# Two-layer graph network over a dense 4096-node adjacency with layer norms

A Trainium2 kernel in raw Bass, and a series of changes to it. Each change is traced through the code, then its result is given.

The kernel streams the 4096 by 4096 adjacency three times in 8 panels of 512 columns or rows, through a ring of 8 SBUF slots filled by the sync queue. In pass 1 and pass 2 the tensor engine accumulates each panel in PSUM bank 0 or 1 by panel parity, while the layer work of the previous panel runs between its slots in banks 2 to 6. Pass 3 transposes row blocks, forms two products per panel, applies small matrix layers and a merge, and stores the normalised rows from `z` by DMA on the ACT queue. In the passes, order between engines comes from counting semaphores, most with thresholds written in the panel number, and `Steps` gives the Vector and Pool engines a counter for their own dependent instructions. Work named with `r` belongs to panel `r` but is issued during panel `r + 1`, or after the loop for the last panel.

## The inputs

The reference program's inputs, by name, type and shape:

~~~text
x: float32 [4096, 128]
adj: float32 [4096, 4096]
L0_gnn_W_in1: float32 [128, 256]
L0_gnn_b_in1: float32 [256]
L0_gnn_W_out1: float32 [256, 256]
L0_gnn_b_out1: float32 [256]
L0_gnn_W_self1: float32 [128, 256]
L0_gnn_b_self1: float32 [256]
L0_gnn_g1: float32 [256]
L0_gnn_be1: float32 [256]
L0_gnn_W_in2: float32 [256, 128]
L0_gnn_b_in2: float32 [128]
L0_gnn_W_out2: float32 [128, 128]
L0_gnn_b_out2: float32 [128]
L0_gnn_W_self2: float32 [256, 128]
L0_gnn_b_self2: float32 [128]
L0_gnn_g2: float32 [128]
L0_gnn_be2: float32 [128]
L1_gnn_x2: float32 [4096, 128]
L1_gnn_eps1: float32 [1]
L1_gnn_eps2: float32 [1]
L1_gnn_W1: float32 [3, 128, 128]
L1_gnn_b1: float32 [3, 128]
L1_gnn_W2: float32 [3, 128, 128]
L1_gnn_b2: float32 [3, 128]
L1_gnn_Wm: float32 [128, 256]
L1_gnn_bm: float32 [128]
~~~

## The kernel

This version passes the check below. Parts that the changes do not touch are left out, as marked.

~~~python
from contextlib import ExitStack
from types import SimpleNamespace
import concourse.bass as bass
from concourse import mybir
FP32 = mybir.dt.float32
F32R = mybir.dt.float32r
I32 = mybir.dt.int32
I8 = mybir.dt.int8
U8 = mybir.dt.uint8
ALU = mybir.AluOpType
ACT = mybir.ActivationFunctionType
AX = mybir.AxisListType
N = 4096
D = 128
H = 256
P = 128
PANEL = 512
PANELS = N // PANEL
SLOTS = 8
BLK = PANEL // P
CHUNKS = N // P
SLOTW = BLK * PANEL
THRESH = 1e-06
EPS = 1e-08
LN_EPS = 1e-05
BIG = 2.0 ** -7
CS_LIMIT = 0.99 * BIG / THRESH
RSQRT_SEED = float(0x5F3759DF)
ACT_ZERO_SLOTS = (0, 2, 4, 6, 7)
DVE_ZERO_SLOTS = tuple(q for q in range(SLOTS) if q not in ACT_ZERO_SLOTS)
class Steps:
    def __init__(self, eng, sem):
        self.eng, self.sem, self.base, self.n = eng, sem, 0, 0
    def did(self, ins):
        ins.then_inc(self.sem, 1)
        self.n += 1
    def settle(self):
        self.eng.wait_ge(self.sem, self.base + self.n)
    def enter(self, base):
        self.base, self.n = base, 0
def panel_loop(eng, steps, per_panel, body):
    body(0, 0)
    before = steps.n if steps else 0
    assert not steps or steps.base == 0
    with eng.Fori(0, (PANELS - 2) // 2) as pair:
        for k in range(2):
# ... lines 47 to 49 left out
            body(p, (1 + k) % 2)
            assert not steps or steps.n == per_panel, (steps.n, per_panel)
    if steps:
        steps.enter(before + (PANELS - 2) * per_panel)
    body(PANELS - 1, (PANELS - 1) % 2)
def gnn_program(nc, x, adj, W_in1, b_in1, W_out1, b_out1, W_self1, b_self1, g1, be1,
# ... lines 56 to 58 left out
    with ctx:
        def sb(name, shape, dt=FP32, where=ctx):
            return where.enter_context(nc.sbuf_tensor(name, shape, dt))
        def sem(name):
            return ctx.enter_context(nc.semaphore(name))
        masked_dram = nc.dram_tensor("masked_adj", [N, N], FP32, kind="Internal").ap()
        cs_dram = nc.dram_tensor("column_sums", [N], FP32, kind="Internal").ap()
# ... lines 66 to 124 left out
        ps = ctx.enter_context(nc.psum_tensor("ps", [P, 8, PANEL], FP32))
# ... lines 126 to 138 left out
        SMALL, T = 2, (3, 4, 5, 6)
        def T2(i):
            return ps[:, T[i], :]
# ... lines 142 to 155 left out
        def pass1_sems(tag):
            names = ("slot_pe", "slot_act", "slot_dve", "folded", "sums_out", "edge_ready", "u_done", "xp_used",
                     "u_copied", "xt_copied", "p12_done", "t1_ready", "z_ready", "stats_ready", "normed",
                     "h_ready", "ht_done", "ht_copied", "w2_done", "v_done", "dve_step", "pool_step")
            return SimpleNamespace(**{n: sem(f"{n}_{tag}") for n in names})
        S1 = pass1_sems("a")
        S1.loaded, S1.xp_in = loaded, xp_in
        SG = pass1_sems("g")
# ... lines 164 to 195 left out
        relu_done = sem("relu_done")
        merged = sem("merged")
        z3_ready = sem("z3_ready")
        stats3 = sem("stats3")
        normed3 = sem("normed3")
        stored = sem("stored")
        dve_step3 = sem("dve_step3")
        rows_of = x.rearrange("(k p) d -> p k d", p=P)
# ... lines 204 to 206 left out
        def column_panel(src, p, q):
            return src.rearrange("(q b r) c -> r q b c", b=BLK, r=P)[:, q, :, bass.ds(p * PANEL, PANEL)]
        def row_panel(p, q):
            return adj[:, q * PANEL:(q + 1) * PANEL].rearrange("(k r) c -> r k c", r=P)[:, bass.ds(p * BLK, BLK), :]
        def blocks(t, p):
            return t[:, bass.ds(p * BLK, BLK)]
        def blocks3(t, p):
            return t[:, bass.ds(p * BLK, BLK), :]
        def one_block(t, p, b):
            return t[:, bass.ds(p * BLK + b, 1), :].rearrange("p o d -> p (o d)")
        def slot_view(q):
            return ring[:, q, :].rearrange("p (b c) -> p b c", b=BLK)
        def sp_pass1(sp, S, src, first_from):
            def panel(p, par):
                for q in range(SLOTS):
                    if first_from is not None and isinstance(p, int) and p == 0:
                        if q >= SLOTS - 2:
                            sp.wait_ge(setup_done, 1)
                    elif not (isinstance(p, int) and p == 0):
                        sp.wait_ge(S.slot_pe, p * SLOTS + (q + 1 - SLOTS))
                        sp.wait_ge(S.slot_act, p * SLOTS + (q + 1 - SLOTS))
                        sp.wait_ge(S.slot_dve, p * SLOTS + (q + 1 - SLOTS))
                    sp.dma_start(slot_view(q), column_panel(src, p, q)).then_inc(S.loaded[q], 16)
                    if q == 2:
                        sp.dma_start(xp[:, par], blocks3(rows_of, p)).then_inc(S.xp_in[par], 16)
            panel_loop(sp, None, 0, panel)
        def sp_pass2(sp, src):
            def panel(p, par):
                for q in range(SLOTS):
                    if isinstance(p, int) and p == 0:
                        sp.wait_ge(S1.slot_pe, (PANELS - 1) * SLOTS + q + 1)
                        sp.wait_ge(S1.slot_act, (PANELS - 1) * SLOTS + q + 1)
                        sp.wait_ge(S1.slot_dve, (PANELS - 1) * SLOTS + q + 1)
                    else:
                        sp.wait_ge(hi2, p * (2 * SLOTS) + (2 * q + 2 - 2 * SLOTS))
                        sp.wait_ge(lo2, p * (2 * SLOTS) + (2 * q + 2 - 2 * SLOTS))
                    sp.dma_start(slot_view(q), column_panel(src, p, q)).then_inc(loaded[q], 16)
                if isinstance(p, int) and p < 2:
                    sp.wait_ge(S1.xp_used, PANELS - 1 + p)
                else:
                    sp.wait_ge(S1.xp_used, PANELS)
                sp.dma_start(xp[:, par], blocks3(rows_of, p)).then_inc(xp_in[par], 16)
            panel_loop(sp, None, 0, panel)
        def sp_x2(sp, p):
            sp.wait_ge(self_used, p + 1)
            sp.dma_start(self2[:, BLK * p:BLK * p + BLK, :], x2_rows[:, BLK * p:BLK * p + BLK, :]).then_inc(x2_in[p], 16)
        def sp_pass3(sp):
            def panel(p, par):
                for q in range(SLOTS):
                    if isinstance(p, int) and p == 0:
                        sp.wait_ge(hi2, (PANELS - 1) * 2 * SLOTS + 2 * q + 2)
                        sp.wait_ge(lo2, (PANELS - 1) * 2 * SLOTS + 2 * q + 2)
                    else:
                        sp.wait_ge(tr_done, p * CHUNKS + (BLK * (q + 1) - CHUNKS))
                    sp.dma_start(slot_view(q), row_panel(p, q)).then_inc(loaded[q], 16)
                if isinstance(p, int) and p == 0:
                    for k in range(PANELS):
                        sp_x2(sp, k)
            panel_loop(sp, None, 0, panel)
        def pe_pass1(pe, S):
            def stage_sums(r):
                pe.wait_ge(S.folded, r + 1)
                for b in range(BLK):
                    last = pe.matmul(ps[:, SMALL, b:b + 1], accf[:, b * P:(b + 1) * P], ones[:, 0:1],
                                     start=True, stop=True)
                last.then_inc(S.sums_out, 1)
            def stage_own(r, par):
                pe.wait_ge(S.edge_ready, r + 1)
                pe.wait_ge(S.xp_in[par], xp_count(r, par))
                for b in range(BLK):
                    last = pe.matmul(ps[:, par, b * P:(b + 1) * P], xp[:, par, b, :], diag[:, b, :],
                                     start=False, stop=True, skip_group_check=True)
                last.then_inc(S.u_done, 1)
                for b in range(BLK):
                    last = pe.transpose(ps[:, T[0], b * P:(b + 1) * P], xp[:, par, b, :], ident[:, :])
                last.then_inc(S.xp_used, 1)
            def stage_layer1(r):
                pe.wait_ge(S.u_copied, r + 1)
                pe.wait_ge(S.xt_copied, r + 1)
                if isinstance(r, int) and r == PANELS - 1:
                    pe.wait_ge(S.v_done, r)
                else:
                    pe.wait_ge(S.slot_dve, r * SLOTS + (SLOTS + 2))
                for b in range(BLK):
                    pe.matmul(ps[:, T[b], 0:H], uts[:, b * P:(b + 1) * P], wA[:, 0, :], start=True, stop=True)
                    pe.matmul(ps[:, T[b], H:2 * H], xts[:, b * P:(b + 1) * P], wA[:, 1, :],
                              start=True, stop=True).then_inc(S.p12_done, 1)
            def stage_hT(r):
                pe.wait_ge(S.h_ready, r + 1)
                for c in range(2):
                    for b in range(BLK):
                        last = pe.transpose(ps[:, T[c], b * P:(b + 1) * P], z[:, b, c * P:(c + 1) * P], ident[:, :])
                    last.then_inc(S.ht_done, 1)
            def stage_layer2(r):
                pe.wait_ge(S.ht_copied, r * 2 + 2)
                for b in range(BLK):
                    for c in range(2):
                        last = pe.matmul(ps[:, T[2 + b // 2], (b % 2) * H:(b % 2) * H + H],
                                         hT[:, c, b * P:(b + 1) * P], wB[:, c, :], start=(c == 0), stop=(c == 1))
                last.then_inc(S.w2_done, 1)
            def panel(p, par):
                after = {}
                if not (isinstance(p, int) and p == 0):
                    r, rp = p - 1, 1 - par
                    after = {0: lambda: stage_sums(r), 1: lambda: stage_own(r, rp), 2: lambda: stage_layer1(r),
                             4: lambda: stage_hT(r), 6: lambda: stage_layer2(r)}
                for q in range(SLOTS):
                    pe.wait_ge(S.loaded[q], (p + 1) * 16)
                    for b in range(BLK):
                        k = BLK * q + b
                        last = pe.matmul(ps[:, par, :], xs[:, k, :], ring[:, q, b * PANEL:(b + 1) * PANEL],
                                         start=(k == 0), stop=False, skip_group_check=True)
                    last.then_inc(S.slot_pe, 1)
                    if q in after:
                        after[q]()
            panel_loop(pe, None, 0, panel)
            r = PANELS - 1
            stage_sums(r)
            stage_own(r, 1)
            stage_layer1(r)
            stage_hT(r)
            stage_layer2(r)
        def xp_count(r, par):
            if isinstance(r, int):
                return 16 * (r // 2 + 1)
            return (r - par) * 8 + 16
        def act_pass1(act, S, detect):
            def count_slot(p, q):
                act.wait_ge(S.loaded[q], (p + 1) * 16)
                col = p * SLOTS + q
                if detect:
                    if not (isinstance(p, int) and p == 0 and q == 0):
                        act.wait_ge(S.slot_act, p * SLOTS + q)
                    ins = act.activation(junk_a[:, :], ring[:, q, :], ACT.Sign, bias=nbig[:, :],
# ... lines 341 to 344 left out
                    ins.then_inc(S.slot_act, 1)
                else:
                    act.sem_inc(S.slot_act, 1)
            def copies(r, rp):
                act.wait_ge(S.u_done, r + 1)
                act.activation(uts[:, :], ps[:, rp, :], ACT.Copy).then_inc(S.u_copied, 1)
                act.wait_ge(S.xp_used, r + 1)
                act.activation(xts[:, :], T2(0), ACT.Copy).then_inc(S.xt_copied, 1)
            def normalise(r):
                act.wait_ge(S.stats_ready, r + 1)
                for b in range(BLK):
                    last = act.activation(z[:, b, :], z[:, b, :], ACT.Identity, scale=ln[:, 3, b:b + 1],
                                          bias=ln[:, 4, b:b + 1])
                last.then_inc(S.normed, 1)
            def relus(r):
                for c in range(2):
                    act.wait_ge(S.ht_done, r * 2 + (c + 1))
                    act.activation(hT[:, c, :], T2(c), ACT.Relu).then_inc(S.ht_copied, 1)
            def panel(p, par):
                post = not (isinstance(p, int) and p == 0)
                for q in range(SLOTS):
                    count_slot(p, q)
                    if post and q == 1:
                        copies(p - 1, 1 - par)
                    if post and q == 3:
                        normalise(p - 1)
                    if post and q == 5:
                        relus(p - 1)
            panel_loop(act, None, 0, panel)
            r = PANELS - 1
            copies(r, 1)
            normalise(r)
            relus(r)
        def pool_pass1(pool, S):
            steps = Steps(pool, S.pool_step)
            def post(r, rp):
                pool.wait_ge(S.edge_ready, r + 1)
                steps.did(pool.tensor_tensor(t1[:, :, :], bw1B[:, :].unsqueeze(1).to_broadcast([P, BLK, H]),
                                             st[:, rp, 2, :].unsqueeze(2).to_broadcast([P, BLK, H]), ALU.mult))
                steps.settle()
                pool.tensor_tensor(t1[:, :, :], t1[:, :, :], bs1B[:, :].unsqueeze(1).to_broadcast([P, BLK, H]),
                                   ALU.add).then_inc(S.t1_ready, 1)
                pool.wait_ge(S.normed, r + 1)
                steps.did(pool.tensor_tensor(z[:, :, :], z[:, :, :],
                                             g1B[:, :].unsqueeze(1).to_broadcast([P, BLK, H]), ALU.mult))
                steps.settle()
                pool.tensor_tensor(z[:, :, :], z[:, :, :], be1B[:, :].unsqueeze(1).to_broadcast([P, BLK, H]),
                                   ALU.add).then_inc(S.h_ready, 1)
            def panel(p, par):
                if not (isinstance(p, int) and p == 0):
                    post(p - 1, 1 - par)
            panel_loop(pool, steps, 2, panel)
            post(PANELS - 1, 1)
        def rsqrt_steps(steps, dve):
            v, half, y, t = ln[:, 0, :], ln[:, 1, :], ln[:, 3, :], ln[:, 2, :]
# ... lines 400 to 413 left out
        def ln_stats(steps, dve, rows):
            for b in range(BLK):
                steps.did(dve.bn_stats(bnst[:, b, :], rows(b)))
            steps.settle()
            dve.memset(spare[:, :], 0.0)
            for b in range(BLK):
                steps.did(dve.bn_aggr(mv[:, b, :], bnst[:, b, :]))
            steps.settle()
            return rsqrt_steps(steps, dve)
        def dve_pass1(dve, S, detect, per_panel):
            steps = Steps(dve, S.dve_step)
            def slot(p, q):
                dve.wait_ge(S.loaded[q], (p + 1) * 16)
                if detect and q in DVE_ZERO_SLOTS:
                    if not (isinstance(p, int) and p == 0 and q <= 1):
                        dve.wait_ge(S.slot_dve, p * SLOTS + (q if q > 1 else 0))
                    dve.tensor_scalar(junk_d[:, :], ring[:, q, :], 0.0, None, ALU.is_equal, ALU.add,
                                      accum_out=nz[:, bass.ds(p * SLOTS + q, 1)])
                if q == 1:
                    if not (isinstance(p, int) and p == 0):
                        dve.wait_ge(S.folded, p)
                    dve.tensor_tensor(acc[:, :], ring[:, 0, :], ring[:, 1, :], ALU.add).then_inc(S.slot_dve, 2)
                elif q > 1:
                    dve.wait_ge(S.slot_dve, p * SLOTS + q)
                    dve.tensor_tensor(acc[:, :], acc[:, :], ring[:, q, :], ALU.add).then_inc(S.slot_dve, 1)
            def fold(p):
                dve.wait_ge(S.slot_dve, p * SLOTS + SLOTS)
                steps.did(dve.tensor_tensor(acc[:, 0:2 * PANEL], acc[:, 0:2 * PANEL], acc[:, 2 * PANEL:], ALU.add))
                steps.settle()
                dve.tensor_tensor(accf[:, :], acc[:, 0:PANEL], acc[:, PANEL:2 * PANEL], ALU.add).then_inc(S.folded, 1)
            def edge(r, rp):
                cs, e, w = ps[:, SMALL, 0:BLK], ed, st[:, rp]
                dve.wait_ge(S.sums_out, r + 1)
                if detect:
                    steps.did(dve.tensor_copy(blocks(cs_all, r), cs))
                    steps.did(dve.tensor_scalar(e[:, 0, :], cs, EPS, None, ALU.add))
                else:
                    steps.did(dve.tensor_scalar(e[:, 1, :], cs, 0.0, None, ALU.add))
                    steps.did(dve.tensor_scalar(e[:, 0, :], blocks(cs_all, r), EPS, None, ALU.add))
# ... lines 453 to 459 left out
                    steps.did(dve.tensor_scalar(diag[:, b, :], ident[:, :], w[:, 1, b:b + 1], None, ALU.mult))
                steps.settle()
                steps.did(dve.tensor_scalar(e[:, 0, :], e[:, 3, :], EPS, None, ALU.add))
                steps.settle()
                steps.did(dve.reciprocal(e[:, 4, :], e[:, 0, :]))
                steps.settle()
                steps.did(dve.tensor_tensor(e[:, 5, :], e[:, 4, :], e[:, 2, :], ALU.mult))
                steps.settle()
                steps.did(dve.tensor_tensor(e[:, 1, :], e[:, 1, :], e[:, 5, :], ALU.mult))
                steps.did(dve.tensor_tensor(e[:, 3, :], e[:, 3, :], e[:, 5, :], ALU.mult))
                steps.settle()
                steps.did(dve.tensor_tensor(w[:, 0, :], e[:, 1, :], w[:, 1, :], ALU.add))
                steps.did(dve.tensor_tensor(w[:, 2, :], e[:, 3, :], w[:, 1, :], ALU.add))
                steps.settle()
                dve.tensor_copy(blocks(s_all, r), w[:, 0, :]).then_inc(S.edge_ready, 1)
            def layer1(r, rp):
                dve.wait_ge(S.t1_ready, r + 1)
                for b in range(BLK):
                    dve.wait_ge(S.p12_done, r * BLK + (b + 1))
                    steps.did(dve.scalar_tensor_tensor(z[:, b, :], ps[:, T[b], 0:H], st[:, rp, 0, b:b + 1],
                                                       t1[:, b, :], ALU.mult, ALU.add))
                steps.settle()
                for b in range(BLK):
                    ins = dve.tensor_tensor(z[:, b, :], z[:, b, :], ps[:, T[b], H:2 * H], ALU.add)
                    steps.did(ins)
                steps.settle()
                dve.sem_inc(S.z_ready, 1)
                ln_stats(steps, dve, lambda b: z[:, b, :]).then_inc(S.stats_ready, 1)
            def layer2(r, rp):
                dve.wait_ge(S.w2_done, r + 1)
                v, t = z[:, :, 0:D], z[:, :, D:2 * D]
                for g in range(2):
                    res = T2(2 + g).rearrange("p (b n) -> p b n", b=2)
                    steps.did(dve.tensor_tensor(v[:, 2 * g:2 * g + 2, :], res[:, :, 0:D],
                                                bb2B[:, :].unsqueeze(1).to_broadcast([P, 2, D]), ALU.add))
# ... lines 495 to 505 left out
                steps.settle()
                dve.sem_inc(S.v_done, 1)
            def panel(p, par):
                post = not (isinstance(p, int) and p == 0)
                if post:
                    r, rp = p - 1, 1 - par
                for q in range(SLOTS):
                    slot(p, q)
                    if post and q == 1:
                        edge(r, rp)
                    if post and q == 3:
                        layer1(r, rp)
                if post:
                    dve.wait_ge(S.sums_out, p)
                fold(p)
                if post:
                    layer2(r, rp)
# ... lines 523 to 528 left out
        def general_gate(eng, gate):
            eng.drain().then_inc(gate, 1)
            eng.wait_ge(gate, 5)
# ... lines 532 to 547 left out
        def dve_general(dve):
# ... lines 549 to 552 left out
            with dve.Fori(0, PANELS) as p:
# ... lines 554 to 559 left out
                for q in range(SLOTS):
                    dve.wait_ge(gen_in, p * (16 * SLOTS) + 16 * (q + 1))
                    for b in range(BLK):
# ... lines 563 to 566 left out
                        steps.settle()
                    dve.sem_inc(gen_masked, 1)
                assert steps.n == per
            dve_pass1(dve, SG, False, PER_DVE1G)
            general_gate(dve, gen_leave)
        def pe_general(pe):
            general_gate(pe, gen_enter)
            pe.transpose(ps[0:CHUNKS, T[0], 0:P], cs_all[:, :], ident[:, :]).then_inc(gen_cs_t, 1)
            pe_pass1(pe, SG)
            general_gate(pe, gen_leave)
        def act_general(act):
            general_gate(act, gen_enter)
            act.wait_ge(gen_cs_t, 1)
            act.activation(crow[:, :], ps[0:CHUNKS, T[0], 0:P], ACT.Copy).then_inc(gen_cs_row, 1)
            act_pass1(act, SG, False)
            general_gate(act, gen_leave)
        def pool_general(pool):
            general_gate(pool, gen_enter)
            pool_pass1(pool, SG)
            general_gate(pool, gen_leave)
        def general(eng, path):
            eng.wait_ge(flag_ready, 1)
            flag = eng.value_load(flag_i[0:1, 0:1], min_val=0, max_val=1)
            with eng.If(flag > 0):
                path(eng)
        PER_DVE1, PER_DVE1G, PER_DVE2, PER_DVE3 = 59, 59, 54, 26
        HALF = SLOTW // 2
        def half_of(t, h):
            k = h % 4
            return t[:, 2 * k:2 * k + 2, :].rearrange("p a n -> p (a n)")
        def split_waits(eng, p, h):
            if isinstance(p, int) and p == 0:
                if h >= 4:
                    eng.wait_ge(used2, h - 3)
            else:
                eng.wait_ge(used2, p * (2 * SLOTS) + (h - 3))
        def act_pass2(act):
            act.wait_ge(S1.v_done, PANELS)
            def half(p, h):
                if h % 2 == 0:
                    act.wait_ge(loaded[h // 2], (p + (PANELS + 1)) * 16)
                split_waits(act, p, h)
                act.activation(half_of(mh, h), ring[:, h // 2, (h % 2) * HALF:(h % 2 + 1) * HALF],
                               ACT.Copy).then_inc(hi2, 1)
            def post_a(r, rp):
                act.wait_ge(used2, r * (2 * SLOTS) + 2 * SLOTS)
                act.activation(uts[:, :], ps[:, rp, :], ACT.Copy).then_inc(y_copied, 1)
            def norm(r, which, dst):
                act.wait_ge(stats2, r * 2 + (which + 1))
                for b in range(BLK):
                    last = act.activation(dst(b), z[:, b, 0:D], ACT.Identity, scale=ln[:, 3, b:b + 1],
                                          bias=ln[:, 4, b:b + 1])
                last.then_inc(normed2, 1)
            def panel(p, par):
                post = not (isinstance(p, int) and p == 0)
                for h in range(2 * SLOTS):
                    half(p, h)
                    if post and h == 1:
                        post_a(p - 1, 1 - par)
                    if post and h == 7:
                        norm(p - 1, 0, lambda b: z[:, b, D:2 * D])
                    if post and h == 13:
                        norm(p - 1, 1, lambda b: z[:, b, D:2 * D])
# ... lines 630 to 633 left out
            norm(r, 1, lambda b: z[:, b, D:2 * D])
        def pool_pass2(pool):
            steps = Steps(pool, pool_step2)
            def post(r):
                pool.wait_ge(normed2, r * 2 + 1)
                steps.did(pool.tensor_tensor(z[:, :, D:2 * D], z[:, :, D:2 * D],
                                             g2B[:, :].unsqueeze(1).to_broadcast([P, BLK, D]), ALU.mult))
                steps.settle()
                pool.tensor_tensor(z[:, :, D:2 * D], z[:, :, D:2 * D],
                                   be2B[:, :].unsqueeze(1).to_broadcast([P, BLK, D]), ALU.add).then_inc(affine2, 1)
            def panel(p, par):
                if not (isinstance(p, int) and p == 0):
                    post(p - 1)
            panel_loop(pool, steps, 1, panel)
            post(PANELS - 1)
        def dve_pass2(dve):
            steps = Steps(dve, dve_step2)
            def half(p, h):
                if h % 2 == 0:
                    dve.wait_ge(loaded[h // 2], (p + (PANELS + 1)) * 16)
                split_waits(dve, p, h)
                dve.wait_ge(hi2, p * (2 * SLOTS) + (h + 1))
                dve.tensor_tensor(half_of(ml, h), ring[:, h // 2, (h % 2) * HALF:(h % 2 + 1) * HALF],
                                  half_of(mh, h).bitcast(FP32), ALU.subtract).then_inc(lo2, 1)
            def layer(r):
                steps.did(dve.tensor_copy(s4[:, :], blocks(s_all, r)))
                steps.settle()
                dve.wait_ge(yt_done, r + 1)
                for b in range(BLK):
                    steps.did(dve.scalar_tensor_tensor(z[:, b, 0:D], ps[:, T[0], b * P:(b + 1) * P], s4[:, b:b + 1],
                                                       one_block(self2, r, b), ALU.mult, ALU.add))
                steps.settle()
                dve.sem_inc(self_used, 1)
                dve.sem_inc(z2_ready, 1)
                ln_stats(steps, dve, lambda b: z[:, b, 0:D]).then_inc(stats2, 1)
            def residual(r, rp):
                dve.wait_ge(affine2, r + 1)
                dve.wait_ge(xp_in[rp], xp2_count(r, rp))
                steps.did(dve.scalar_tensor_tensor(z[:, :, 0:D], z[:, :, D:2 * D], 0.0, xp[:, rp], ALU.max, ALU.add))
                steps.settle()
                ln_stats(steps, dve, lambda b: z[:, b, 0:D]).then_inc(stats2, 1)
            def split_x1(r):
                dve.wait_ge(normed2, r * 2 + 2)
                steps.did(dve.tensor_copy(blocks3(x1h, r), z[:, :, D:2 * D]))
                steps.settle()
                steps.did(dve.tensor_tensor(blocks3(x1l, r), z[:, :, D:2 * D], blocks3(x1h, r).bitcast(FP32),
                                            ALU.subtract))
                steps.settle()
                dve.sem_inc(x1_done, 1)
            def panel(p, par):
                post = not (isinstance(p, int) and p == 0)
                for h in range(2 * SLOTS):
                    half(p, h)
                    if post and h == 5:
                        layer(p - 1)
                    if post and h == 11:
                        residual(p - 1, 1 - par)
                if post:
                    split_x1(p - 1)
            panel_loop(dve, steps, PER_DVE2, panel)
            r = PANELS - 1
            layer(r)
            residual(r, 1)
            split_x1(r)
        def xp2_count(r, par):
            if isinstance(r, int):
                return 16 * (PANELS // 2 + r // 2 + 1)
            return (r - par) * 8 + (16 + 8 * PANELS)
        def pe_pass2(pe):
            def stage(r):
                pe.wait_ge(y_copied, r + 1)
                if isinstance(r, int) and r == PANELS - 1:
                    pe.wait_ge(z2_ready, r)
                for b in range(BLK):
                    last = pe.transpose(ps[:, T[0], b * P:(b + 1) * P], uts[:, b * P:(b + 1) * P], ident[:, :])
                last.then_inc(yt_done, 1)
            def panel(p, par):
                post = not (isinstance(p, int) and p == 0)
                for h in range(2 * SLOTS):
                    pe.wait_ge(hi2, p * (2 * SLOTS) + (h + 1))
                    if h == 0:
                        pe.wait_ge(S1.u_copied, PANELS)
                    for a in range(2):
                        k = 2 * h + a
                        m = mh[:, 2 * (h % 4) + a, :]
                        pe.matmul(ps[:, par, :], vh[:, k, :], m, start=(k == 0), stop=False)
                        pe.matmul(ps[:, par, :], vl[:, k, :], m, start=False, stop=False)
                    pe.wait_ge(lo2, p * (2 * SLOTS) + (h + 1))
                    for a in range(2):
                        k = 2 * h + a
                        last = pe.matmul(ps[:, par, :], vh[:, k, :], ml[:, 2 * (h % 4) + a, :], start=False,
                                         stop=(k == CHUNKS - 1))
                    last.then_inc(used2, 1)
                    if post and h == 3:
                        stage(p - 1)
            panel_loop(pe, None, 0, panel)
            stage(PANELS - 1)
        TR, M3 = (3, 4), (5, 6)
        A3 = ((0, 2), (1, 7))
        def pe_pass3(pe):
            def transposes(p, k):
                q, jc = k // BLK, k % BLK
                if jc == 0:
                    pe.wait_ge(loaded[q], (p + (2 * PANELS + 1)) * 16)
                if isinstance(p, int) and p == 0:
                    if k >= 2:
                        pe.wait_ge(hi3, k - 1)
                        pe.wait_ge(lo3, k - 1)
                    else:
                        pe.wait_ge(z2_ready, PANELS)
                else:
                    pe.wait_ge(hi3, p * CHUNKS + (k - 1))
                    pe.wait_ge(lo3, p * CHUNKS + (k - 1))
                for b in range(BLK):
                    last = pe.transpose(ps[:, TR[k % 2], b * P:(b + 1) * P],
                                        ring[:, q, b * PANEL + jc * P:b * PANEL + (jc + 1) * P], ident[:, :])
                last.then_inc(tr_done, 1)
            def products(p, par, k):
                a1, a2 = A3[par]
                h, l = mh[:, k % 8, :], ml[:, k % 8, :]
                pe.wait_ge(hi3, p * CHUNKS + (k + 1))
                for bank, sh, sl in ((a1, x1h, x1l), (a2, vh, vl)):
                    pe.matmul(ps[:, bank, :], sh[:, k, :], h, start=(k == 0), stop=False)
                    pe.matmul(ps[:, bank, :], sl[:, k, :], h, start=False, stop=False)
                pe.wait_ge(lo3, p * CHUNKS + (k + 1))
                for bank, sh in ((a1, x1h), (a2, vh)):
                    last = pe.matmul(ps[:, bank, :], sh[:, k, :], l, start=False, stop=(k == CHUNKS - 1))
                last.then_inc(used3, 1)
            def mlp(r, layer):
                if layer == 0:
                    pe.wait_ge(a_copied, r * 2 + 2)
                else:
                    pe.wait_ge(relu_done, r * 6 + 2 * layer)
                for g, (w, src) in enumerate(((w1t, uts), (w2t, xts))):
                    last = pe.matmul(ps[:, M3[g], :], w[:, layer, :], src[:, :], start=True, stop=True)
                    last.then_inc(mlp_done, 1)
            def merge(r):
                pe.wait_ge(relu_done, r * 6 + 6)
                for b in range(BLK):
                    pe.matmul(ps[:, M3[0], b * P:(b + 1) * P], uts[:, b * P:(b + 1) * P], wmt[:, 0, :],
                              start=True, stop=False, skip_group_check=True)
                    last = pe.matmul(ps[:, M3[0], b * P:(b + 1) * P], xts[:, b * P:(b + 1) * P], wmt[:, 1, :],
                                     start=False, stop=True, skip_group_check=True)
                last.then_inc(merged, 1)
            pe.wait_ge(x1_done, PANELS)
            pe.wait_ge(x2_hi, PANELS)
            pe.wait_ge(x2_lo, PANELS)
            def panel(p, par):
                post = not (isinstance(p, int) and p == 0)
                if isinstance(p, int) and p == 0:
                    transposes(p, 0)
                for k in range(CHUNKS):
                    if k + 1 < CHUNKS:
                        transposes(p, k + 1)
                    elif not (isinstance(p, int) and p == PANELS - 1):
                        transposes(p + 1, 0)
                    products(p, par, k)
                    if post and k in (3, 7, 11):
                        mlp(p - 1, (k - 3) // 4)
                    if post and k == 15:
                        merge(p - 1)
# ... lines 795 to 799 left out
        def act_x2(act):
            for k in range(PANELS):
                act.wait_ge(used2, (PANELS - 1) * 2 * SLOTS + 2 * k + 2)
                act.wait_ge(x2_in[k], 16)
                act.activation(vh[:, BLK * k:BLK * k + BLK, :], self2[:, BLK * k:BLK * k + BLK, :],
                               ACT.Copy).then_inc(x2_hi, 1)
        def dve_x2(dve):
            for k in range(PANELS):
                dve.wait_ge(x2_in[k], 16)
                dve.wait_ge(x2_hi, k + 1)
                dve.tensor_tensor(vl[:, BLK * k:BLK * k + BLK, :], self2[:, BLK * k:BLK * k + BLK, :],
                                  vh[:, BLK * k:BLK * k + BLK, :].bitcast(FP32), ALU.subtract).then_inc(x2_lo, 1)
        def buffer_free(eng, p, k):
            if isinstance(p, int) and p == 0:
                if k >= 8:
                    eng.wait_ge(used3, k - 7)
                else:
                    eng.wait_ge(used2, PANELS * 2 * SLOTS)
            else:
                eng.wait_ge(used3, p * CHUNKS + (k - 7))
        def act_pass3(act):
            act.sem_inc(stored, 16)
            act_x2(act)
            def chunk(p, k):
                act.wait_ge(tr_done, p * CHUNKS + (k + 1))
                buffer_free(act, p, k)
                act.activation(mh[:, k % 8, :], ps[:, TR[k % 2], :], ACT.Copy).then_inc(hi3, 1)
            def copies(r, rp):
                act.wait_ge(used3, r * CHUNKS + CHUNKS)
                for g, dst in enumerate((uts, xts)):
                    act.activation(dst[:, :], ps[:, A3[rp][g], :], ACT.Copy, scale=scl[:, g:g + 1]) \
                        .then_inc(a_copied, 1)
            def relus(r, layer):
                for g, dst in enumerate((uts, xts)):
                    act.wait_ge(mlp_done, r * 6 + (2 * layer + 2))
                    act.activation(dst[:, :], ps[:, M3[g], :], ACT.Relu, bias=bcol[:, g, layer:layer + 1]) \
                        .then_inc(relu_done, 1)
            def norm(r, rp):
                act.wait_ge(stats3, r + 1)
                act.wait_ge(stored, r * 16 + 16)
                for b in range(BLK):
                    last = act.activation(z[:, b, D:2 * D], z[:, b, 0:D], ACT.Identity, scale=ln[:, 3, b:b + 1],
                                          bias=ln[:, 4, b:b + 1])
                last.then_inc(normed3, 1)
                act.wait_ge(normed3, r + 1)
                act.dma_start(blocks3(out_rows, r), z[:, :, D:2 * D]).then_inc(stored, 16)
            def panel(p, par):
                post = not (isinstance(p, int) and p == 0)
                for k in range(CHUNKS):
                    chunk(p, k)
                    if post and k == 0:
                        copies(p - 1, 1 - par)
                    if post and k in (4, 8, 12):
                        relus(p - 1, (k - 4) // 4)
                    if post and k == 24:
                        norm(p - 1, 1 - par)
            panel_loop(act, None, 0, panel)
            r = PANELS - 1
            copies(r, 1)
            for layer in range(3):
                relus(r, layer)
            norm(r, 1)
            act.wait_ge(stored, 16 * PANELS + 16)
        def dve_pass3(dve):
            dve_x2(dve)
            steps = Steps(dve, dve_step3)
            def chunk(p, k):
                buffer_free(dve, p, k)
                dve.wait_ge(hi3, p * CHUNKS + (k + 1))
                dve.tensor_tensor(ml[:, k % 8, :], ps[:, TR[k % 2], :], mh[:, k % 8, :].bitcast(FP32),
                                  ALU.subtract).then_inc(lo3, 1)
            def residual(r, rp):
                zz = z[:, :, 0:D]
                steps.did(dve.tensor_tensor(zz, blocks3(x1h, r).bitcast(FP32), blocks3(x1l, r).bitcast(FP32), ALU.add))
                steps.settle()
                steps.did(dve.tensor_tensor(zz, zz, bmB[:, :].unsqueeze(1).to_broadcast([P, BLK, D]), ALU.add))
                steps.settle()
                dve.wait_ge(merged, r + 1)
                steps.did(dve.tensor_tensor(zz, zz, ps[:, M3[0], :].rearrange("p (b d) -> p b d", b=BLK), ALU.add))
                steps.settle()
                dve.sem_inc(z3_ready, 1)
                ln_stats(steps, dve, lambda b: z[:, b, 0:D]).then_inc(stats3, 1)
            def panel(p, par):
                post = not (isinstance(p, int) and p == 0)
                for k in range(CHUNKS):
                    chunk(p, k)
                    if post and k == 18:
                        residual(p - 1, 1 - par)
            panel_loop(dve, steps, PER_DVE3, panel)
            residual(PANELS - 1, 1)
        block = ctx.enter_context(nc.Block())
        @block.sync
        def _(sp):
            sp.dma_start(st_in1, W_in1).then_inc(weights_in, 16)
            sp.dma_start(st_out1, W_out1.rearrange("(c k) n -> k c n", c=2)).then_inc(weights_in, 16)
            sp.dma_start(st_in2, W_in2.rearrange("(c k) n -> k c n", c=2)).then_inc(weights_in, 16)
            sp.dma_start(st_out2, W_out2).then_inc(weights_in, 16)
            sp.dma_start(st_w1, W1.rearrange("l o i -> o l i")).then_inc(weights_in, 16)
            sp.dma_start(st_w2, W2.rearrange("l o i -> o l i")).then_inc(weights_in, 16)
# ... lines 899 to 909 left out
        @block.gpsimd
        def _(pool):
            pool.memset(ident[:, :], 0.0).then_inc(const_ready, 1)
            pool.memset(ones[:, :], 1.0).then_inc(const_ready, 1)
            pool.memset(nbig[:, :], -BIG).then_inc(const_ready, 1)
            pool.wait_ge(const_ready, 3)
            pool.affine_select(out=ident[:, :], in_=ident[:, :], compare_op=ALU.not_equal, fill=1.0, base=0,
                               pattern=[[-1, P]], channel_multiplier=1).then_inc(const_ready, 1)
            pool_pass1(pool, S1)
            general(pool, pool_general)
            pool_pass2(pool)
        @block.scalar
        def _(act):
# ... lines 923 to 979 left out
        def _(dve):
# ... lines 981 to 984 left out
            dve.drain()
            dve.sem_inc(setup_c, 2)
            dve.tensor_tensor(bs1B[:, :], bs1B[:, :], st_bs, ALU.add)
            dve.tensor_tensor(bo2B[:, :], bo2B[:, :], st_bo, ALU.add)
# ... lines 989 to 1009 left out
_INS = ['x', 'adj'] + ['L0_gnn_' + n for n in ('W_in1', 'b_in1', 'W_out1', 'b_out1', 'W_self1', 'b_self1', 'g1', 'be1',
                                               'W_in2', 'b_in2', 'W_out2', 'b_out2', 'W_self2', 'b_self2', 'g2', 'be2')] \
    + ['L1_gnn_' + n for n in ('x2', 'eps1', 'eps2', 'W1', 'b1', 'W2', 'b2', 'Wm', 'bm')]
_OUTS = [((N, D), 'float32')]
def kernel(**inputs):
# ... lines 1015 to 1020 left out
    for name in _INS:
        a = _np.ascontiguousarray(inputs[name])
        arrays[f"in_{name}_dram"] = a
        args.append(nc.dram_tensor(f"in_{name}_dram", a.shape, _mybir.dt.from_np(a.dtype), kind="ExternalInput").ap())
    for i, (shape, dtype) in enumerate(_OUTS):
        dt = _mybir.dt.from_np(_np.dtype(dtype))
        args.append(nc.dram_tensor(f"out_{i}_dram", shape, dt, kind="ExternalOutput").ap())
# ... lines 1028 to 1032 left out
~~~

## The check

Each version is built for the chip and then run in the instruction-level simulator with its race detector on. The run must end, and the outputs must be finite and agree with the reference within bounds. A version can fail by a data race (a PSUM bank conflict among them), a semaphore race, a deadlock, NaN or inf, wrong values, a read of memory that it has not written, or a refusal by the build. The simulator fills memory that was never written with NaN and refuses most reads of bytes that still belong to an earlier tile.

## Change 1, to the kernel above

~~~diff
--- before.py
+++ after.py
@@ -277,16 +277,16 @@
                     last = pe.matmul(ps[:, par, b * P:(b + 1) * P], xp[:, par, b, :], diag[:, b, :],
                                      start=False, stop=True, skip_group_check=True)
                 last.then_inc(S.u_done, 1)
+                if not (isinstance(r, int) and r == 0):
+                    pe.wait_ge(S.ht_copied, r * 2)
                 for b in range(BLK):
                     last = pe.transpose(ps[:, T[0], b * P:(b + 1) * P], xp[:, par, b, :], ident[:, :])
                 last.then_inc(S.xp_used, 1)
             def stage_layer1(r):
                 pe.wait_ge(S.u_copied, r + 1)
                 pe.wait_ge(S.xt_copied, r + 1)
-                if isinstance(r, int) and r == PANELS - 1:
+                if not (isinstance(r, int) and r == 0):
                     pe.wait_ge(S.v_done, r)
-                else:
-                    pe.wait_ge(S.slot_dve, r * SLOTS + (SLOTS + 2))
                 for b in range(BLK):
                     pe.matmul(ps[:, T[b], 0:H], uts[:, b * P:(b + 1) * P], wA[:, 0, :], start=True, stop=True)
                     pe.matmul(ps[:, T[b], H:2 * H], xts[:, b * P:(b + 1) * P], wA[:, 1, :],
@@ -359,6 +359,8 @@
             def relus(r):
                 for c in range(2):
                     act.wait_ge(S.ht_done, r * 2 + (c + 1))
+                    if c == 0 and not (isinstance(r, int) and r == 0):
+                        act.wait_ge(S.w2_done, r)
                     act.activation(hT[:, c, :], T2(c), ACT.Relu).then_inc(S.ht_copied, 1)
             def panel(p, par):
                 post = not (isinstance(p, int) and p == 0)
@@ -379,6 +381,8 @@
             steps = Steps(pool, S.pool_step)
             def post(r, rp):
                 pool.wait_ge(S.edge_ready, r + 1)
+                if not (isinstance(r, int) and r == 0):
+                    pool.wait_ge(S.z_ready, r)
                 steps.did(pool.tensor_tensor(t1[:, :, :], bw1B[:, :].unsqueeze(1).to_broadcast([P, BLK, H]),
                                              st[:, rp, 2, :].unsqueeze(2).to_broadcast([P, BLK, H]), ALU.mult))
                 steps.settle()
@@ -474,6 +478,9 @@
                 dve.tensor_copy(blocks(s_all, r), w[:, 0, :]).then_inc(S.edge_ready, 1)
             def layer1(r, rp):
                 dve.wait_ge(S.t1_ready, r + 1)
+                if not (isinstance(r, int) and r == 0):
+                    dve.wait_ge(S.v_done, r)
+                    dve.wait_ge(S.ht_done, r * 2)
                 for b in range(BLK):
                     dve.wait_ge(S.p12_done, r * BLK + (b + 1))
                     steps.did(dve.scalar_tensor_tensor(z[:, b, :], ps[:, T[b], 0:H], st[:, rp, 0, b:b + 1],
@@ -702,7 +709,7 @@
         def pe_pass2(pe):
             def stage(r):
                 pe.wait_ge(y_copied, r + 1)
-                if isinstance(r, int) and r == PANELS - 1:
+                if not (isinstance(r, int) and r == 0):
                     pe.wait_ge(z2_ready, r)
                 for b in range(BLK):
                     last = pe.transpose(ps[:, T[0], b * P:(b + 1) * P], uts[:, b * P:(b + 1) * P], ident[:, :])
@@ -762,6 +769,8 @@
             def mlp(r, layer):
                 if layer == 0:
                     pe.wait_ge(a_copied, r * 2 + 2)
+                    if not (isinstance(r, int) and r == 0):
+                        pe.wait_ge(z3_ready, r)
                 else:
                     pe.wait_ge(relu_done, r * 6 + 2 * layer)
                 for g, (w, src) in enumerate(((w1t, uts), (w2t, xts))):
@@ -818,7 +827,6 @@
             else:
                 eng.wait_ge(used3, p * CHUNKS + (k - 7))
         def act_pass3(act):
-            act.sem_inc(stored, 16)
             act_x2(act)
             def chunk(p, k):
                 act.wait_ge(tr_done, p * CHUNKS + (k + 1))
@@ -826,6 +834,8 @@
                 act.activation(mh[:, k % 8, :], ps[:, TR[k % 2], :], ACT.Copy).then_inc(hi3, 1)
             def copies(r, rp):
                 act.wait_ge(used3, r * CHUNKS + CHUNKS)
+                if not (isinstance(r, int) and r == 0):
+                    act.wait_ge(merged, r)
                 for g, dst in enumerate((uts, xts)):
                     act.activation(dst[:, :], ps[:, A3[rp][g], :], ACT.Copy, scale=scl[:, g:g + 1]) \
                         .then_inc(a_copied, 1)
@@ -836,7 +846,6 @@
                         .then_inc(relu_done, 1)
             def norm(r, rp):
                 act.wait_ge(stats3, r + 1)
-                act.wait_ge(stored, r * 16 + 16)
                 for b in range(BLK):
                     last = act.activation(z[:, b, D:2 * D], z[:, b, 0:D], ACT.Identity, scale=ln[:, 3, b:b + 1],
                                           bias=ln[:, 4, b:b + 1])
@@ -859,7 +868,7 @@
             for layer in range(3):
                 relus(r, layer)
             norm(r, 1)
-            act.wait_ge(stored, 16 * PANELS + 16)
+            act.wait_ge(stored, 16 * PANELS)
         def dve_pass3(dve):
             dve_x2(dve)
             steps = Steps(dve, dve_step3)
~~~

The change adds cross-engine waits in all three passes, makes `stage_layer1` wait on `v_done` rather than `slot_dve`, and drops the initial `sem_inc` on `stored` and the `stored` wait in `norm`. Two things are to be checked: whether each `v_done` wait in `stage_layer1` and `layer1` can always be met, and whether `norm` writes `z[:, b, D:2 * D]` only after the previous output DMA has read it.

`layer2` ends with `dve.sem_inc(S.v_done, 1)`, so count `r` comes from `layer2(r - 1)` at the end of the Vector engine's panel `r`. That call needs `w2_done` at `r`, raised by `stage_layer2(r - 1)` after slot 6 of tensor panel `r`. The waits stand later: `stage_layer1(r)` after slot 2 and `layer1(r)` after slot 3 of panel `r + 1`. Both can be met.

`norm(r, rp)` writes `z[:, b, D:2 * D]` with four activations and then issues `act.dma_start(blocks3(out_rows, r), z[:, :, D:2 * D]).then_inc(stored, 16)`. The Trainium skill's page "DMA: Bandwidth & Descriptors" states that only the full 16 shows that a transfer is complete; issuing it shows nothing.

With `act.wait_ge(stored, r * 16 + 16)` deleted, `norm(1)` writes the same columns behind `stats3` at 2. That count comes from `residual(1)`, whose own wait is on `merged`, a tensor-engine count. The ACT queue next asks for `stored` after the last `norm`, at 128. So `norm(1)` can overwrite `z` with `stored` still 0 while the first output DMA reads it: a data race.

Verdict: it fails with a data race.

Result: the version failed with a data race.

~~~text
RaceCondition: Single-core race (core 0)
WRITE(z) without proper synchronization with prior op READ(z) that updates stored to 16, but this WRITE only waited on stored >= 0. The prior op is SDMA packets on HWDGE queue of Activation (qActDynamicHW) engines 0,1,2,3,4,5,6,7,8,9,10,11,12,13,14,15 (#17 on engine 0).
Prior Instruction I-2631 : ACT DMACopy out=[dt.float32@out_0_dram_set:R[Activation_tmp_2629][[128, 128], [16384, 4], [1, 128]], R64[Activation_bcreg1_lo:Activation_bcreg1_hi]] in=[dt.float32@z_set+128:[[1024, 128], [256, 4], [1, 128]], R64[Activation_bcreg1_lo:Activation_bcreg1_hi]] queue=qActDynamicHW mode=Copy oob_is_err=True cce_op=AluOpType.bypass single_packet=False ant_dge_precooked=True  update:S[stored]+=16
[cut]
~~~

## Change 2, to the kernel above

~~~diff
--- before.py
+++ after.py
@@ -283,10 +283,8 @@
             def stage_layer1(r):
                 pe.wait_ge(S.u_copied, r + 1)
                 pe.wait_ge(S.xt_copied, r + 1)
-                if isinstance(r, int) and r == PANELS - 1:
+                if not (isinstance(r, int) and r == 0):
                     pe.wait_ge(S.v_done, r)
-                else:
-                    pe.wait_ge(S.slot_dve, r * SLOTS + (SLOTS + 2))
                 for b in range(BLK):
                     pe.matmul(ps[:, T[b], 0:H], uts[:, b * P:(b + 1) * P], wA[:, 0, :], start=True, stop=True)
                     pe.matmul(ps[:, T[b], H:2 * H], xts[:, b * P:(b + 1) * P], wA[:, 1, :],
~~~

The change makes `stage_layer1` wait on `v_done` for every panel but a literal first one, in place of the `slot_dve` wait used for all but the last panel. Two things are to be checked: whether `v_done` at `r` covers every earlier read of the PSUM banks in `T` that `stage_layer1` overwrites, and whether `layer2` raises `v_done` to `r` without needing work the tensor engine issues after that wait.

`stage_layer1(r)` overwrites banks 3 to 6. Before it, `layer1(r - 1)` reads all four, `relus(r - 1)` reads `T2(0)` and `T2(1)`, `layer2(r - 1)` reads `T2(2 + g)`, and `copies(r)` reads `T2(0)`. The last is covered by the kept `xt_copied` wait at `r + 1`. `v_done` reaches `r` after the `steps.settle()` that closes `layer2(r - 1)`; `layer1(r - 1)` settled its reads earlier on the same engine. `layer2(r - 1)` began behind `w2_done` at `r`, and `stage_layer2(r - 1)` behind `ht_copied` at `2r`, both reads of each `relus` call. All reads are covered. At run-time `r` of 0 the threshold is 0, and panel 0 called none of these three.

`layer2(r - 1)` closes the Vector engine's panel `r`. Up to there that engine asks the tensor engine for `sums_out` at `r`, `p12_done` at `4r` and `w2_done` at `r`, issued after slots 0, 2 and 6 of panel `r`. Loads of panel `r` need `slot_pe` of at most `8r`, counted in panel `r - 1`. The new wait stands after slot 2 of panel `r + 1`, behind all of these, so it is met.

Verdict: it passes the check.

Result: the version passed the check.

## Change 3, to the kernel above

~~~diff
--- before.py
+++ after.py
@@ -359,6 +359,8 @@
             def relus(r):
                 for c in range(2):
                     act.wait_ge(S.ht_done, r * 2 + (c + 1))
+                    if c == 0 and not (isinstance(r, int) and r == 0):
+                        act.wait_ge(S.w2_done, r)
                     act.activation(hT[:, c, :], T2(c), ACT.Relu).then_inc(S.ht_copied, 1)
             def panel(p, par):
                 post = not (isinstance(p, int) and p == 0)
@@ -379,6 +381,8 @@
             steps = Steps(pool, S.pool_step)
             def post(r, rp):
                 pool.wait_ge(S.edge_ready, r + 1)
+                if not (isinstance(r, int) and r == 0):
+                    pool.wait_ge(S.z_ready, r)
                 steps.did(pool.tensor_tensor(t1[:, :, :], bw1B[:, :].unsqueeze(1).to_broadcast([P, BLK, H]),
                                              st[:, rp, 2, :].unsqueeze(2).to_broadcast([P, BLK, H]), ALU.mult))
                 steps.settle()
~~~

The change adds a `w2_done` wait before the first activation in `relus` and a `z_ready` wait before the first write of `t1` in `pool_pass1`. Two things are to be checked: whether `stage_layer2` for the previous panel can always raise `w2_done` to `r` before `relus` needs it, and whether `layer1` can raise `z_ready` to `r` without depending on the `post` call that waits.

`relus(r)` first waits for `ht_done` at `2r + 1`, which `stage_hT(r)` raises after slot 4 of tensor panel `r + 1`. `stage_layer2(r - 1)` was issued after slot 6 of panel `r` and raises `w2_done` once, making `r`. It needs `ht_copied` at `2r`, two counts from each of `relus(0)` to `relus(r - 1)`, all earlier on the ACT queue than the waiting call. Nothing it needs lies behind the new wait, so `w2_done` reaches `r`.

`post(r, rp)` first waits for `edge_ready` at `r + 1`, raised by `edge(r)` after slot 1 of the Vector engine's panel `r + 1`. `layer1(r - 1)` stands after slot 3 of panel `r` and executes `dve.sem_inc(S.z_ready, 1)`, the `r`-th count. It needs `t1_ready` at `r`, raised by `post(r - 1)`, and `p12_done` up to `4r`, raised by `stage_layer1(r - 1)`. Neither comes from `post(r)`.

At run-time `r` of 0 both thresholds are 0. The waits add nothing to `steps.n`, so the Pool count of 2 per panel still holds.

Verdict: it passes the check.

Result: the version passed the check.

## Change 4, on top of change 2

~~~diff
--- before.py
+++ after.py
@@ -277,6 +277,8 @@
                     last = pe.matmul(ps[:, par, b * P:(b + 1) * P], xp[:, par, b, :], diag[:, b, :],
                                      start=False, stop=True, skip_group_check=True)
                 last.then_inc(S.u_done, 1)
+                if not (isinstance(r, int) and r == 0):
+                    pe.wait_ge(S.ht_copied, r * 2)
                 for b in range(BLK):
                     last = pe.transpose(ps[:, T[0], b * P:(b + 1) * P], xp[:, par, b, :], ident[:, :])
                 last.then_inc(S.xp_used, 1)
@@ -310,6 +312,8 @@
                              4: lambda: stage_hT(r), 6: lambda: stage_layer2(r)}
                 for q in range(SLOTS):
                     pe.wait_ge(S.loaded[q], (p + 1) * 16)
+                    if q == 0 and not (isinstance(p, int) and p < 2):
+                        pe.wait_ge(S.u_copied, p - 1)
                     for b in range(BLK):
                         k = BLK * q + b
                         last = pe.matmul(ps[:, par, :], xs[:, k, :], ring[:, q, b * PANEL:(b + 1) * PANEL],
~~~

The change adds a `ht_copied` wait before the transposes in `stage_own` and a `u_copied` wait before the first slot's matmuls in `panel` of `pe_pass1`. Two things are to be checked: whether `copies` can raise `u_copied` to `p - 1` without work the tensor engine issues after that wait, and whether `ht_copied` at `r * 2` counts exactly the `relus` reads of `T[0]` that precede the transposes.

`copies(r, rp)` raises `u_copied` once, so `p - 1` is reached by `copies(p - 2)`. That call stands after slot 1 of ACT panel `p - 1` and needs `u_done` at `p - 1`, from `stage_own(p - 2)` after slot 1 of tensor panel `p - 1`. The wait sits before slot 0 of panel `p`. Between the two, `stage_layer1(p - 2)` already executes `pe.wait_ge(S.u_copied, r + 1)`, which is the same `p - 1`, so the new wait finds its count present. At run-time `p` of 1 it asks for 0.

`relus` raises `ht_copied` twice a call, for `T2(0)` and `T2(1)`. Before the transposes of `stage_own(r)`, the calls `relus(0)` to `relus(r - 1)` give `2r`. `relus(r)` cannot add to that, since it waits for `ht_done` at `2r + 1`, which `stage_hT(r)` raises after slot 4, behind these transposes after slot 1. The value `2r` therefore means exactly the earlier reads. `stage_layer2(r - 1)`, after slot 6 of panel `r`, has already waited for `ht_copied` at `2r`, so the tensor engine does not stall here.

Verdict: it passes the check.

Result: the version passed the check.

## Change 5, on top of change 2

~~~diff
--- before.py
+++ after.py
@@ -277,6 +277,8 @@
                     last = pe.matmul(ps[:, par, b * P:(b + 1) * P], xp[:, par, b, :], diag[:, b, :],
                                      start=False, stop=True, skip_group_check=True)
                 last.then_inc(S.u_done, 1)
+                if not (isinstance(r, int) and r == 0):
+                    pe.wait_ge(S.ht_copied, r * 2)
                 for b in range(BLK):
                     last = pe.transpose(ps[:, T[0], b * P:(b + 1) * P], xp[:, par, b, :], ident[:, :])
                 last.then_inc(S.xp_used, 1)
@@ -357,6 +359,8 @@
             def relus(r):
                 for c in range(2):
                     act.wait_ge(S.ht_done, r * 2 + (c + 1))
+                    if c == 0 and not (isinstance(r, int) and r == 0):
+                        act.wait_ge(S.w2_done, r)
                     act.activation(hT[:, c, :], T2(c), ACT.Relu).then_inc(S.ht_copied, 1)
             def panel(p, par):
                 post = not (isinstance(p, int) and p == 0)
@@ -377,6 +381,8 @@
             steps = Steps(pool, S.pool_step)
             def post(r, rp):
                 pool.wait_ge(S.edge_ready, r + 1)
+                if not (isinstance(r, int) and r == 0):
+                    pool.wait_ge(S.z_ready, r)
                 steps.did(pool.tensor_tensor(t1[:, :, :], bw1B[:, :].unsqueeze(1).to_broadcast([P, BLK, H]),
                                              st[:, rp, 2, :].unsqueeze(2).to_broadcast([P, BLK, H]), ALU.mult))
                 steps.settle()
@@ -472,6 +478,9 @@
                 dve.tensor_copy(blocks(s_all, r), w[:, 0, :]).then_inc(S.edge_ready, 1)
             def layer1(r, rp):
                 dve.wait_ge(S.t1_ready, r + 1)
+                if not (isinstance(r, int) and r == 0):
+                    dve.wait_ge(S.v_done, r)
+                    dve.wait_ge(S.ht_done, r * 2)
                 for b in range(BLK):
                     dve.wait_ge(S.p12_done, r * BLK + (b + 1))
                     steps.did(dve.scalar_tensor_tensor(z[:, b, :], ps[:, T[b], 0:H], st[:, rp, 0, b:b + 1],
@@ -700,7 +709,7 @@
         def pe_pass2(pe):
             def stage(r):
                 pe.wait_ge(y_copied, r + 1)
-                if isinstance(r, int) and r == PANELS - 1:
+                if not (isinstance(r, int) and r == 0):
                     pe.wait_ge(z2_ready, r)
                 for b in range(BLK):
                     last = pe.transpose(ps[:, T[0], b * P:(b + 1) * P], uts[:, b * P:(b + 1) * P], ident[:, :])
@@ -760,6 +769,8 @@
             def mlp(r, layer):
                 if layer == 0:
                     pe.wait_ge(a_copied, r * 2 + 2)
+                    if not (isinstance(r, int) and r == 0):
+                        pe.wait_ge(z3_ready, r)
                 else:
                     pe.wait_ge(relu_done, r * 6 + 2 * layer)
                 for g, (w, src) in enumerate(((w1t, uts), (w2t, xts))):
@@ -816,7 +827,6 @@
             else:
                 eng.wait_ge(used3, p * CHUNKS + (k - 7))
         def act_pass3(act):
-            act.sem_inc(stored, 16)
             act_x2(act)
             def chunk(p, k):
                 act.wait_ge(tr_done, p * CHUNKS + (k + 1))
@@ -824,6 +834,8 @@
                 act.activation(mh[:, k % 8, :], ps[:, TR[k % 2], :], ACT.Copy).then_inc(hi3, 1)
             def copies(r, rp):
                 act.wait_ge(used3, r * CHUNKS + CHUNKS)
+                if not (isinstance(r, int) and r == 0):
+                    act.wait_ge(merged, r)
                 for g, dst in enumerate((uts, xts)):
                     act.activation(dst[:, :], ps[:, A3[rp][g], :], ACT.Copy, scale=scl[:, g:g + 1]) \
                         .then_inc(a_copied, 1)
@@ -834,7 +846,6 @@
                         .then_inc(relu_done, 1)
             def norm(r, rp):
                 act.wait_ge(stats3, r + 1)
-                act.wait_ge(stored, r * 16 + 16)
                 for b in range(BLK):
                     last = act.activation(z[:, b, D:2 * D], z[:, b, 0:D], ACT.Identity, scale=ln[:, 3, b:b + 1],
                                           bias=ln[:, 4, b:b + 1])
@@ -857,7 +868,7 @@
             for layer in range(3):
                 relus(r, layer)
             norm(r, 1)
-            act.wait_ge(stored, 16 * PANELS + 16)
+            act.wait_ge(stored, 16 * PANELS)
         def dve_pass3(dve):
             dve_x2(dve)
             steps = Steps(dve, dve_step3)
@@ -867,6 +878,8 @@
                 dve.tensor_tensor(ml[:, k % 8, :], ps[:, TR[k % 2], :], mh[:, k % 8, :].bitcast(FP32),
                                   ALU.subtract).then_inc(lo3, 1)
             def residual(r, rp):
+                if not (isinstance(r, int) and r == 0):
+                    dve.wait_ge(normed3, r)
                 zz = z[:, :, 0:D]
                 steps.did(dve.tensor_tensor(zz, blocks3(x1h, r).bitcast(FP32), blocks3(x1l, r).bitcast(FP32), ALU.add))
                 steps.settle()
@@ -876,6 +889,8 @@
                 steps.did(dve.tensor_tensor(zz, zz, ps[:, M3[0], :].rearrange("p (b d) -> p b d", b=BLK), ALU.add))
                 steps.settle()
                 dve.sem_inc(z3_ready, 1)
+                if not (isinstance(r, int) and r == 0):
+                    dve.wait_ge(stored, r * 16)
                 ln_stats(steps, dve, lambda b: z[:, b, 0:D]).then_inc(stats3, 1)
             def panel(p, par):
                 post = not (isinstance(p, int) and p == 0)
~~~

The change adds cross-engine waits in all three passes, removes the initial `sem_inc` on `stored`, and moves the per-panel `stored` wait from `norm` to `residual`, which also gains a `normed3` wait. Two things are to be checked: whether `stored` at `r * 16`, passed on through `stats3`, orders each output DMA's read of `z` before `norm` overwrites it, and whether no added wait closes a cycle between engines.

With `act.sem_inc(stored, 16)` gone, `stored` counts output DMAs alone. While `residual(r)` waits for `16r`, `norm(r)` is still held by `stats3` at `r + 1`, so at most `r` DMAs have been issued, worth `16r`. By the Trainium skill's page "DMA: Bandwidth & Descriptors" that sum is complete only when their data has landed. `ln_stats` raises `stats3` behind the wait, and `norm(r)` writes `z` behind `stats3`, so each read precedes the overwrite. The closing 128 equals eight DMAs.

Each added wait stands in work issued during panel `r + 1` or in the tail and names a count made in panel `r`. In pass 1 `z_ready`, `ht_done`, `ht_copied`, `w2_done` and `v_done` come after slots 3, 4, 5, 6 and the fold. In pass 2 `z2_ready` follows half 5. In pass 3 `merged`, `z3_ready`, `normed3` and `stored` follow chunks 15, 18, 24 and 24. Panel `r` itself waits backwards, as `p * CHUNKS + (k - 7)` on `used3` shows; the look-ahead `transposes(p + 1, 0)` needs a load gated by panel `r`'s `tr_done`. No path leads forward, so no cycle forms.

Verdict: it passes the check.

Result: the version passed the check.

## Change 6, on top of change 5

~~~diff
--- before.py
+++ after.py
@@ -359,8 +359,6 @@
             def relus(r):
                 for c in range(2):
                     act.wait_ge(S.ht_done, r * 2 + (c + 1))
-                    if c == 0 and not (isinstance(r, int) and r == 0):
-                        act.wait_ge(S.w2_done, r)
                     act.activation(hT[:, c, :], T2(c), ACT.Relu).then_inc(S.ht_copied, 1)
             def panel(p, par):
                 post = not (isinstance(p, int) and p == 0)
@@ -381,8 +379,6 @@
             steps = Steps(pool, S.pool_step)
             def post(r, rp):
                 pool.wait_ge(S.edge_ready, r + 1)
-                if not (isinstance(r, int) and r == 0):
-                    pool.wait_ge(S.z_ready, r)
                 steps.did(pool.tensor_tensor(t1[:, :, :], bw1B[:, :].unsqueeze(1).to_broadcast([P, BLK, H]),
                                              st[:, rp, 2, :].unsqueeze(2).to_broadcast([P, BLK, H]), ALU.mult))
                 steps.settle()
~~~

The change removes the `w2_done` wait from `relus` and the `z_ready` wait from `post` in `pool_pass1`. Two things are to be checked: whether `ht_done` alone orders the previous `stage_layer2` reads of `hT` before `relus` overwrites it, and whether `edge_ready` at `r + 1` implies that the previous `layer1` has finished reading `t1`.

`stage_layer2(r - 1)` reads `hT` after slot 6 of tensor panel `r`. `stage_hT(r)` is issued after slot 4 of panel `r + 1`, and its last transpose for `c` of 0 carries count `2r + 1` of `ht_done`, since each earlier panel gave two. The Trainium skill's page "TensorE: Matmul & The Clock Gate" states that matmuls start and end in program order, and that a transpose is a matmul. When `relus(r)` passes `act.wait_ge(S.ht_done, r * 2 + (c + 1))` with `c` of 0, every matmul that read the old `hT` has ended. `ht_done` orders the overwrite.

`layer1(r - 1)` reads `t1[:, b, :]` in four `scalar_tensor_tensor` instructions, each counted by `steps.did`, and the following `steps.settle()` holds the Vector engine until they complete. That is after slot 3 of its panel `r`. `edge(r)` comes after slot 1 of panel `r + 1` and ends with the `tensor_copy` that raises `edge_ready` to `r + 1`. Pool's `post(r)` writes `t1` behind that count, so the four reads are finished. Both removed waits named events already implied.

Verdict: it passes the check.

Result: the version passed the check.
